# A change to a kernel

A Trainium2 kernel in Tile. Each change is traced through the code before it is run; then its result is given, and at the end why.

## The inputs

From the reference program:

~~~python
kernel_name = 'mk_conv_attn_hybrid_d4_conv_nhwc256_0fd46f'
~~~

The reference program's inputs, by name, type and shape:

~~~text
x: float32 [4, 32, 32, 256]
L0_conv_ln1_g: float32 [256]
L0_conv_ln1_b: float32 [256]
L0_conv_w_in: float32 [256, 512]
L0_conv_b_in: float32 [512]
L0_conv_conv_w: float32 [3, 3, 1, 512]
L0_conv_conv_b: float32 [512]
L0_conv_w_x: float32 [512, 144]
L0_conv_w_dt: float32 [16, 512]
L0_conv_dt_bias: float32 [512]
L0_conv_A_log: float32 [512, 64]
L0_conv_D_skip: float32 [512]
L0_conv_ln2_g: float32 [512]
L0_conv_ln2_b: float32 [512]
L0_conv_w_out: float32 [512, 256]
L0_conv_b_out: float32 [256]
L1_conv_w1: float32 [1, 1, 256, 128]
L1_conv_b1: float32 [128]
L1_conv_g1: float32 [128]
L1_conv_be1: float32 [128]
L1_conv_m1: float32 [128]
L1_conv_v1: float32 [128]
L1_conv_w2: float32 [3, 3, 4, 128]
L1_conv_b2: float32 [128]
L1_conv_g2: float32 [128]
L1_conv_be2: float32 [128]
L1_conv_m2: float32 [128]
L1_conv_v2: float32 [128]
L1_conv_w3: float32 [1, 1, 128, 256]
L1_conv_b3: float32 [256]
L2_attn_edge_index: int32 [2, 69632]
L2_attn_Wq: float32 [256, 256]
L2_attn_bq: float32 [256]
L2_attn_Wk: float32 [256, 256]
L2_attn_bk: float32 [256]
L2_attn_Wv: float32 [256, 256]
L2_attn_bv: float32 [256]
L2_attn_Wo: float32 [256, 256]
L2_attn_bo: float32 [256]
L2_attn_gamma: float32 [256]
L2_attn_beta: float32 [256]
L2_ffn_router_w: float32 [8, 256]
L2_ffn_w1: float32 [8, 256, 256]
L2_ffn_b1: float32 [8, 256]
L2_ffn_w2: float32 [8, 256, 256]
L2_ffn_b2: float32 [8, 256]
L3_attn_W_in: float32 [256, 1024]
L3_attn_b_in: float32 [1024]
L3_attn_W_conv: float32 [512, 512]
L3_attn_b_conv: float32 [512]
L3_attn_A_log: float32 [512, 16]
L3_attn_W_bc: float32 [512, 32]
L3_attn_b_bc: float32 [32]
L3_attn_W_dt: float32 [512, 512]
L3_attn_b_dt: float32 [512]
L3_attn_W_out: float32 [512, 256]
L3_attn_b_out: float32 [256]
L3_ffn_gate_w: float32 [256, 8]
L3_ffn_gate_b: float32 [8]
L3_ffn_W1: float32 [8, 256, 512]
L3_ffn_b1: float32 [8, 512]
L3_ffn_W2: float32 [8, 512, 256]
L3_ffn_b2: float32 [8, 256]
~~~

## The kernel

This version passes the check below. Parts that the changes do not touch are left out, as marked.

~~~python
from contextlib import ExitStack
from itertools import chain
# ... lines 3 to 9 stand in the diff
AF = mybir.ActivationFunctionType
ALU = mybir.AluOpType
AX = mybir.AxisListType
PSUM = bass.MemoryType.PSUM
DRAM = bass.MemoryType.DRAM
P = 128
NB = 4
L = 1024
TB = L // P
C = 256
DI = 512
DC = DI // P
# ... lines 22 to 27 stand in the diff
    ("front", 0, None), ("front", 1, None), ("front", 2, None), ("front", 3, None), ("middle", 0, (0, 0)),
    ("middle", 1, (0, 1)), ("middle", 2, (0, 2)), ("middle", 3, (0, 3)), ("last", 0, (3, 0)),
    ("last", 1, (3, 1)), ("last", 2, (3, 2)), ("last", 3, (3, 3)),
)
EARLY = 1
SAFE = 40.0
SCATTERED = 1
AHEAD = 12
LATEST = 5
DRAIN = 4
BETWEEN = 8
LEAD, LAG, TICKS = 0.0, 4.0, 2
VEC_PACKS = (
# ... lines 41 to 51 left out
    (("L2_ffn_b1", 16), ("L3_ffn_b1", 32)),
# ... lines 53 to 68 left out
def by_columns(per, fixed, of=0):
# ... lines 70 to 73 left out
class Metered:
    COST = {
# ... lines 76 to 83 left out
        "scalar": {"activation": by_columns(0.95, 0.18), "copy": by_columns(0.95, 0.18)},
        "gpsimd": {
            "tensor_tensor": by_columns(2.3, 0.06), "memset": by_columns(1.0, 0.1),
            "indirect_dma_start": lambda **_: 1.0,
# ... lines 88 to 91 left out
    def __getattr__(self, key):
        got = getattr(self.what, key)
        if self.name is None:
            return Metered(got, self.clock, key) if key in self.COST else got
        cost = self.COST[self.name].get(key)
        if cost is None:
            return got
        def run(*args, **kw):
            self.clock[self.name] += cost(*args, **kw)
            return got(*args, **kw)
        return run
class Wait(tuple):
    pass
END = object()
class Hybrid:
    def __init__(self, ctx, tc, a, out):
# ... lines 108 to 110 left out
        self.const = const = ctx.enter_context(tc.tile_pool(name="const", bufs=1))
        self.dram = ctx.enter_context(tc.tile_pool(name="dram", bufs=1, space=DRAM))
        self.ident = const.tile([P, P], F32, name="ident")
# ... lines 114 to 116 left out
        order = const.tile([P, NEXP], I32, name="order")
        nc.gpsimd.iota(order, pattern=[[-1, NEXP]], base=NEXP, channel_multiplier=0)
        self.order = const.tile([P, NEXP], F32, name="orderf")
# ... lines 120 to 124 left out
        self.x0 = const.tile([P, TB, C], F32, name="x0")
        nc.sync.dma_start(self.x0, self.image(a["x"].rearrange("b h w c -> (b h w) c"), 0))
        self.w_in0 = self.weight(const, "L0_conv_w_in", 2)
        self.vec = {}
        first = self.load_vectors(const, 0)
        for _ in self.norm(const, self.x0, TB, self.x0, "ln0"):
            pass
        with tc.tile_pool(name="vpsum", bufs=1, space=PSUM) as pp:
# ... lines 133 to 139 left out
    def keep(self, key, shape, dtype=F32):
        self.mem[key] = self.dram.tile(
            shape, dtype, name="_".join(str(k) for k in key)
        )
        return self.mem[key]
    def side_psum(self, pool):
        self.psum, self.turn = pool, 0
    def ps(self, name, shape=(P, 512), dtype=F32):
        self.turn += 1
        tag, bufs = (("s", 2), ("s", 2), ("acc", 1))[self.turn % 3]
        return self.psum.tile(list(shape), dtype, tag=tag, name=name, bufs=bufs)
    def pipe(self, items, *steps, cost=1.0, cut=False):
        items = list(items)
        for tick in range(len(items) + len(steps) - 1):
            for s in reversed(range(len(steps))):
                if 0 <= tick - s < len(items):
                    steps[s](items[tick - s])
                    if cut and s:
                        yield cost
            yield cost if tick < len(items) else 0.5
    def load_vectors(self, sp, n):
        nc, a, pack = self.nc, self.a, VEC_PACKS[n]
        rows = sum(k for _, k in pack)
# ... lines 163 to 175 left out
    def turn_vectors(self, n, stage, ps):
        rows = stage.shape[0]
# ... lines 178 to 184 left out
    def rows(self, name):
# ... lines 186 to 209 left out
    def norm(self, pool, src, n, out, tag):
        nc = self.nc
        mv = pool.tile([P, n, 2], F32, tag=tag + "_mv", name=tag + "_mv")
        def stats(j):
            st = pool.tile([P, 6], F32, tag=tag + "_st", name=tag + "_st", bufs=2)
            nc.vector.bn_stats(st, src[:, j, :])
            nc.vector.bn_aggr(mv[:, j, :], st)
        yield from self.pipe(range(n), stats, cost=0.8)
# ... lines 218 to 228 left out
    def turned(self, src, n, dst, gain=None):
        nc = self.nc
        def one(item):
            c, g = item
            ps = self.ps("ps_tr")
            for k in range(4):
                nc.tensor.transpose(
                    ps[:, k * P : (k + 1) * P], src[:, 4 * g + k, c * P : (c + 1) * P], self.ident
                )
            to = dst[:, c, g * 512 : (g + 1) * 512]
            if gain is None:
                nc.scalar.copy(to, ps)
            else:
                nc.scalar.activation(
                    to, ps, AF.Identity, bias=gain[1][:, c : c + 1], scale=gain[0][:, c : c + 1]
                )
        yield from self.pipe([(c, g) for c in range(2) for g in range(n // 4)], one, cost=0.8)
# ... lines 246 to 252 left out
    def mm(self, ps, w, src, chunks, cols):
        for k in range(chunks):
            self.nc.tensor.matmul(
                ps, lhsT=w(k), rhs=src[:, k, cols], start=(k == 0), stop=(k == chunks - 1)
            )
    def scan_setup(self, stage, name, n):
        nc, pool = self.nc, self.const
        G = P // n
# ... lines 261 to 269 left out
        for k, raw in raws.items():
            m = raw.shape[0]
            turned = stage.tile([m, P], F32, name=f"At{k}_" + name)
# ... lines 273 to 280 left out
        for s in range(3):
            rows = slice(32 * s, 32 * s + 32)
# ... lines 283 to 287 left out
        mine = stage.tile([P, G], F32, name="mine_" + name)
# ... lines 289 to 299 left out
    def scans(self, mp, psum):
        nc = self.nc
        units = []
        for scan in SCANS:
            G = P // self.states[scan[0]]
# ... lines 305 to 311 left out
        chunks, rows, waiting = {}, {}, []
# ... lines 313 to 317 left out
        def load_rows(scan):
            bct, n = self.mem["bc", *scan], self.states[scan[0]]
            both = mp.tile([P, 2, L], F32, tag="rows", name="rows", bufs=2)
# ... lines 321 to 363 left out
        def chunks_ahead(k, late=False):
            if not late and unit(k + AHEAD) and units[k + AHEAD][2:] == (0, 0, 0):
                waiting.append(k + AHEAD)
            while waiting:
# ... lines 368 to 374 left out
                chunk(waiting.pop(0))
# ... lines 376 to 385 left out
        def load(k):
            scan, d, c, i, j = units[k]
            n = self.states[scan[0]]
            G = P // n
# ... lines 390 to 395 left out
        def decay(k):
            scan, d, c, i, j = units[k]
            G = P // self.states[scan[0]]
# ... lines 399 to 402 left out
        def first(k):
# ... lines 404 to 407 left out
            G = P // self.states[scan[0]]
# ... lines 409 to 416 left out
        def pair(k):
# ... lines 418 to 425 left out
            for g in range(2):
                for j in range(2):
                    at = 32 * (2 * g + j)
# ... lines 429 to 483 left out
    def advance(self):
# ... lines 485 to 496 left out
        cost = next(self.stage, None)
# ... lines 498 to 500 left out
        if isinstance(cost, Wait):
            self.wait = tuple(cost)
        return cost
    def run(self):
# ... lines 505 to 508 left out
        with tc.tile_pool(name="scan", bufs=1) as mp, tc.tile_pool(
            name="scps", bufs=1, space=PSUM
        ) as psum, tc.tile_pool(name="sdps", bufs=1, space=PSUM) as side, tc.manual_schedule():
# ... lines 512 to 529 left out
    def steps(self, fp, key, w, src, chunks, bias, u, between=None):
# ... lines 531 to 534 left out
        got = {}
# ... lines 536 to 554 left out
        def add(item, by=nc.gpsimd):
            d, g = item
            r, e, one, l = got[item]
            nc.vector.scalar_tensor_tensor(e, one, -1.0, e, ALU.add, ALU.subtract)
            by.tensor_tensor(l, l, e, ALU.subtract)
            by.tensor_tensor(r, l, r, ALU.add)
            by.tensor_tensor(l, r, u[:, d, g * 512 : (g + 1) * 512], ALU.mult)
        def split(item):
# ... lines 563 to 565 left out
            X = fp.tile([P, 3, 512], BF16, tag="parts", name="parts", bufs=3)
            rest = tile2("x", 2)
# ... lines 568 to 571 left out
        def low(item, by=nc.gpsimd):
            rest, X = got[item]
            by.tensor_tensor(X[:, 2, :], rest, X[:, 1, :], ALU.subtract)
        def store(item):
            d, g = item
            _, X = got.pop(item)
# ... lines 578 to 582 left out
        items = [(d, g) for d in range(DC) for g in range(2)]
        if between is not None:
            ahead, items = items[:2], items[2:]
# ... lines 586 to 603 left out
        yield from self.pipe(items, project, add, split, low, store, cost=3.0)
    def prepare0(self, st):
        nc, vec = self.nc, self.vec
# ... lines 607 to 609 left out
        ps = self.ps("ps_b", (P, C))
# ... lines 611 to 625 left out
        ps = self.ps("ps_m", (P, C))
# ... lines 627 to 634 left out
    def front(self, b):
        nc, tc, vec = self.nc, self.tc, self.vec
        R, N = 16, 64
        key = (0, b)
        with tc.tile_pool(name=f"f{b}", bufs=1, side="right") as op:
# ... lines 640 to 643 left out
            with tc.tile_pool(name=f"fa{b}", bufs=1, side="right") as fp:
# ... lines 645 to 647 left out
                    x = fp.tile([P, TB, C], F32, name="x0")
# ... lines 649 to 699 left out
                            diag = fp.tile([P, 9, P], F32, tag="diag", name="diag", bufs=2)
# ... lines 701 to 737 left out
            with tc.tile_pool(name=f"fb{b}", bufs=1, side="right") as fp:
# ... lines 739 to 764 left out
    def image(self, flat, b):
        return flat[b * L : (b + 1) * L, :].rearrange("(j p) c -> p j c", p=P)
# ... lines 767 to 770 left out
    def back0(self, b, tb):
        nc, tc, vec = self.nc, self.tc, self.vec
        with tc.tile_pool(name=f"k{b}", bufs=1, side="right") as sp:
# ... lines 774 to 777 left out
            def fetch(d):
                nc.sync.dma_start(u[:, d, :], self.mem["u", 0, b, d])
                yield from self.scanned((0, b), [y[:, k, :] for k in range(DC)], d)
# ... lines 781 to 807 left out
            def stats(j):
                st = sp.tile([P, 6], F32, tag="b0st", name="b0st", bufs=2)
# ... lines 810 to 821 left out
            def add(j):
                nc.vector.scalar_tensor_tensor(
                    tb[:, j, :], got.pop(j)[:, :C], r[:, j : j + 1], tb[:, j, :], ALU.mult, ALU.add
                )
            yield from self.pipe(range(TB), project, add, cost=1.7)
    def prepare1(self, st):
        nc, vec = self.nc, self.vec
        G, CG = 32, 4
# ... lines 830 to 835 left out
        w2 = st.tile([P, 9, P], F32, name="w2")
# ... lines 837 to 864 left out
    def layer1(self, b, tb):
        nc, tc = self.nc, self.tc
        with tc.tile_pool(name=f"l1{b}", bufs=1, side="right") as fp:
            w1 = self.weight(fp, "L1_conv_w1", 2, self.a["L1_conv_w1"].rearrange("i j c m -> (i j c) m"))
            w3 = fp.tile([P, C], F32, name="w3")
            nc.sync.dma_start(w3, self.a["L1_conv_w3"].rearrange("i j c m -> (i j c) m"))
            w2 = fp.tile([P, 9, P], F32, name="w2_")
# ... lines 872 to 888 left out
            def conv(item):
# ... lines 890 to 902 left out
                if k == 8:
                    nc.scalar.activation(
                        h2[:, g * 512 : (g + 1) * 512], ps, AF.Relu,
                        bias=self.shift1[1], scale=self.scale1[1],
# ... lines 907 to 915 left out
            def add(j):
                tj = tb[:, 2 * j : 2 * j + 2, :]
                nc.vector.tensor_tensor(tj, got.pop(j), tj, ALU.add)
                nc.scalar.activation(tj, tj, AF.Relu)
            yield from self.pipe(range(TB // 2), up, add, cost=1.0)
    def mask_prepare(self):
# ... lines 922 to 924 left out
        full, rest = divmod(ne, P)
        self.mask = self.ctx.enter_context(
            tc.tile_pool(name="maskd", bufs=1, space=DRAM)
# ... lines 928 to 932 left out
        with tc.tile_pool(name="mprep", bufs=1) as mp:
            neg = mp.tile([P, 2048], F32, name="neg")
            nc.gpsimd.memset(neg, NEG)
            ends = mp.tile([P, 2, ne], F32, name="ends")
# ... lines 937 to 980 left out
            order = mp.tile([P, ne], F32, name="sorted")
            few = SCATTERS[0][1]
# ... lines 983 to 1011 left out
    def scatter(self):
        nc, tc = self.nc, self.tc
        ne = self.where.shape[1]
        def zeros(j):
            nc.gpsimd.indirect_dma_start(
                out=self.mask,
                out_offset=bass.IndirectOffsetOnAxis(ap=self.where[:, j : j + 1], axis=0),
                in_=self.zero,
                in_offset=None,
                bounds_check=L * L - 1,
                oob_is_err=False,
            )
        for i, (first, end) in enumerate(SCATTERS):
# ... lines 1025 to 1042 left out
    def prepare2(self, st):
        nc, vec = self.nc, self.vec
# ... lines 1045 to 1047 left out
        ps = self.ps("ps_bo", (P, C))
# ... lines 1049 to 1063 left out
        self.onesb = self.const.tile([P, P], BF16, name="onesb")
# ... lines 1065 to 1067 left out
    def attention(self, b, tb):
        nc, tc, vec = self.nc, self.tc, self.vec
        with tc.tile_pool(name=f"at{b}", bufs=1, side="right") as op:
# ... lines 1071 to 1079 left out
            with tc.tile_pool(name=f"aa{b}", bufs=1, side="right") as fp:
# ... lines 1081 to 1084 left out
                def project(item):
                    w, dst, bias, sc, c, g = item
# ... lines 1087 to 1092 left out
                yield from self.pipe(
# ... lines 1094 to 1100 left out
                    project, cost=1.7,
# ... lines 1102 to 1121 left out
            with tc.tile_pool(name=f"ab{b}", bufs=1, side="right") as fp:
                yield from self.shift(fp, qT, kT, mT, maskT, go, f"large{b}")
            with tc.tile_pool(name=f"ac{b}", bufs=1, side="right") as fp:
# ... lines 1125 to 1160 left out
    def finished(self, b, fp, tb, nh, att, xa, wo, tag=None):
# ... lines 1162 to 1184 left out
        ps = self.ps("ps_n3", (P, 2, 64))
# ... lines 1186 to 1196 left out
        with tc.If(go, preferred_fallthrough_block=True, label=label):
# ... lines 1198 to 1201 left out
    def row_max(self, fp, qT, kT, mT, mask):
# ... lines 1203 to 1206 left out
        got = {}
        yield 1.0
        def scores(item):
# ... lines 1210 to 1212 left out
            for i in range(2):
                rows = slice(64 * (hp % 2) + 32 * i, 64 * (hp % 2) + 32 * i + 32)
# ... lines 1215 to 1225 left out
        def largest(item):
            nb, hp, g = item
            two = got.pop(item)
# ... lines 1229 to 1231 left out
        yield from self.pipe(
            [(nb, hp, g) for nb in range(TB) for hp in range(4) for g in range(2)],
            scores, largest, cost=1.4,
        )
        m = fp.tile([P, TB, HEADS], F32, name="mneg")
        nc.vector.tensor_reduce(m, mx, AX.X, ALU.max, negate=True)
# ... lines 1238 to 1252 left out
        yield from self.pipe([(c, g) for c in range(2) for g in range(2)], turn, cost=0.8)
    def heads(self, fp, halves, qT, kT, v, maskT, mT):
        nc = self.nc
        got, acc = {}, {}
        def scores(step):
            nh, hp, kb = step
            qs = slice(nh * 512, (nh + 1) * 512)
            c, at = hp // 2, 64 * (hp % 2)
            alone = self.alone
            if alone:
                both = self.scan_psum.tile([P, 2, 512], F32, tag="x", name="ps_sx", bufs=2)
                two = [both[:, i, :] for i in range(2)]
            else:
                two = [self.psum.tile([P, 512], F32, tag="s", name="ps_sc", bufs=2) for _ in range(2)]
            rows = [slice(at + 32 * i, at + 32 * i + 32) for i in range(2)]
            for i in range(2):
                nc.tensor.matmul(
                    two[i], lhsT=kT[rows[i], c, kb * P : (kb + 1) * P], rhs=qT[rows[i], c, qs],
                    start=True, stop=False,
                )
            for i in range(2):
                nc.tensor.matmul(
                    two[i], lhsT=self.onesb[rows[i], :], rhs=mT[rows[i], c, qs],
# ... lines 1276 to 1278 left out
            for i in range(2):
                nc.tensor.matmul(
                    two[i], lhsT=self.identb, rhs=maskT[:, kb, qs], start=False, stop=True
                )
            if alone:
                nc.scalar.activation(p, both, AF.Exp)
                return
            for i in range(2):
                nc.scalar.activation(p[:, i, :], two[i], AF.Exp)
        def values(step):
            nh, hp, kb = step
            c, at = hp // 2, 64 * (hp % 2)
            if kb == 0:
                acc[0] = self.psum.tile([P, 512], F32, tag="acc", name="ps_at", bufs=1)
            p = got.pop(step)
# ... lines 1294 to 1301 left out
            if kb == TB - 1:
                raw, sums = halves[nh]
                nc.scalar.copy(raw[at : at + 64, c, :], acc[0][:64, :])
                nc.scalar.copy(sums[at : at + 64, c, :], acc[0][64:, :])
        return scores, values
    def projected(self, fp, nh, att, xa, wo, tag):
        nc = self.nc
        y = fp.tile([P, 4, C], F32, tag="y", name="y_at")
        got = {}
        def project(j):
            got[j] = ps = (
                self.psum.tile([P, 2, C], F32, tag=tag, name="ps_wo", bufs=2) if tag
                else self.ps("ps_wo", (P, 2, C))
# ... lines 1315 to 1322 left out
        def add(j):
            m = nh * 4 + 2 * j
            nc.vector.tensor_tensor(y[:, 2 * j : 2 * j + 2, :], got.pop(j), xa[:, m : m + 2, :], ALU.add)
        yield from self.pipe(range(2), project, add, cost=1.7)
        return y
    def normed(self, fp, tb, nh, y):
        nc = self.nc
        yield from self.norm(fp, y, 4, y, "lny")
        for j in range(0, 4, 2):
            yj, tj = y[:, j : j + 2, :], tb[:, nh * 4 + j : nh * 4 + j + 2, :]
            nc.gpsimd.tensor_tensor(yj, yj, self.gamma.unsqueeze(1).to_broadcast([P, 2, C]), ALU.mult)
# ... lines 1334 to 1336 left out
    def prepare_moe(self, st):
        nc, a = self.nc, self.a
        self.router, self.b2, raws = {}, {}, {}
        for which, router, b2 in (
            (2, "L2_ffn_router_w", "L2_ffn_b2"), (3, "L3_ffn_gate_w", "L3_ffn_b2")
        ):
            wr = self.const.tile([P, 2, NEXP], F32, name=f"wr{which}")
            if a[router].shape[0] == NEXP:
                raws[which] = st.tile([NEXP, C], F32, name=f"raw{which}")
                nc.sync.dma_start(raws[which], a[router])
            else:
                nc.sync.dma_start(wr, a[router].rearrange("(k p) e -> p k e", p=P))
            self.router[which] = wr
            self.b2[which] = self.const.tile([NEXP, C], F32, name=f"b2{which}")
            nc.sync.dma_start(self.b2[which], a[b2])
        self.gb = self.const.tile([P, NEXP], F32, name="gb")
        nc.sync.dma_start(
# ... lines 1354 to 1360 stand in the diff
                nc.tensor.transpose(
                    ps[:, k * NEXP : (k + 1) * NEXP], raw[:, k * P : (k + 1) * P],
                    self.ident[:NEXP, :NEXP],
                )
            nc.vector.tensor_copy(
                self.router[which].rearrange("p k e -> p (k e)"), ps[:, : 2 * NEXP]
            )
    def moe(self, which, b, tb, side="right", pause=False):
        nc, tc, a = self.nc, self.tc, self.a
        w1, w2, b1, hidden = (
            (a["L2_ffn_w1"], a["L2_ffn_w2"], self.vec["L2_ffn_b1"], 256) if which == 2
# ... lines 1372 to 1377 stand in the diff
            xT = (
                self.x0.rearrange("p (k j) c -> p k (j c)", k=2) if side == "left"
                else xp.tile([P, 2, L], F32, name="xTm")
# ... lines 1381 to 1390 stand in the diff
                we2 = op.tile([P, KH, C], F32, tag="we2", name="we2", bufs=2)
                nc.sync.dma_start(we2, w2[e].rearrange("(k p) n -> p k n", p=P))
                return we1, we2
            if not pause:
                begin()
            with tc.tile_pool(name=f"mg{which}{b}", bufs=1, side=side) as gp:
                xn = gp.tile([P, TB, C], F32, name="xnm")
                yield from self.norm(gp, tb, TB, xn, "lnm")
                self.passed.add(("normed", b))
                yield from self.turned(xn, TB, xT)
                lg = gp.tile([P, TB, NEXP], F32, name="lg")
                ps = self.ps("ps_lg", (P, TB, NEXP))
                for j in range(TB):
                    for k in range(2):
                        nc.tensor.matmul(
                            ps[:, j, :], lhsT=xT[:, k, j * P : (j + 1) * P],
                            rhs=self.router[which][:, k, :], start=(k == 0), stop=(k == 1),
                        )
                self.passed.add(("logits", b))
                yield 3.0
                if which == 2:
                    nc.vector.tensor_copy(lg, ps)
                else:
                    nc.vector.tensor_tensor(
                        lg, ps, self.gb.unsqueeze(1).to_broadcast([P, TB, NEXP]), ALU.add
                    )
                yield 0.5
                if which == 2:
                    for j in range(0, TB, 2):
# ... lines 1420 to 1427 stand in the diff
                    for k in range(4):
                        nc.tensor.transpose(
                            ps[:NEXP, k * P : (k + 1) * P], cw[:, 4 * g + k, :], self.ident
                        )
                    nc.scalar.copy(cT[:, g * 512 : (g + 1) * 512], ps[:NEXP, :])
                yield from self.pipe(range(2), turn, cost=0.8)
                got = {}
                def last(j):
                    got[j] = ps = self.ps("ps_b2", (P, 2, C))
                    for i in range(2):
                        m = 2 * j + i
                        nc.tensor.matmul(
                            ps[:, i, :], lhsT=cT[:, m * P : (m + 1) * P], rhs=self.b2[which],
                            start=True, stop=True,
                        )
                def add(j):
                    tj = tb[:, 2 * j : 2 * j + 2, :]
                    nc.vector.tensor_tensor(tj, got.pop(j), tj, ALU.add)
                yield from self.pipe(range(TB // 2), last, add, cost=1.0)
            if pause:
# ... lines 1448 to 1453 stand in the diff
                kind, e, g, i = item
                we1, we2 = weights[e]
                if kind == "h":
                    if i == 0:
                        hidden_of[e, g] = op.tile([P, KH, 512], F32, tag="h", name="h_m", bufs=2)
                        if g == 1 and e + 1 < NEXP:
                            weights[e + 1] = expert_weights(e + 1)
                    got[item] = ps = self.ps("ps_h")
                    self.mm(
                        ps, lambda k: we1[:, k, i * P : (i + 1) * P], xT, 2,
                        slice(g * 512, (g + 1) * 512),
                    )
                    return
                h = hidden_of[e, g]
                got[item] = ps = self.ps("ps_e", (P, 2, C))
                if beside:
                    got[item] = ps, op.tile([P, 2, C], F32, tag="ym", name="y_m", bufs=2)
                for s in range(2):
                    m = 2 * i + s
                    for f in range(KH):
                        nc.tensor.matmul(
                            ps[:, s, :], lhsT=h[:, f, m * P : (m + 1) * P], rhs=we2[:, f, :],
                            start=(f == 0), stop=(f == KH - 1),
                        )
            def two(item):
                kind, e, g, i = item
                if kind == "h":
                    nc.scalar.activation(
                        hidden_of[e, g][:, i, :], got.pop(item), AF.Gelu,
                        bias=b1[:, e * KH + i : e * KH + i + 1],
                    )
                    return
                if beside:
                    ps, y = got[item]
                    for s in range(2):
                        m = 4 * g + 2 * i + s
                        nc.scalar.activation(y[:, s, :], ps[:, s, :], AF.Copy, scale=cw[:, m, e : e + 1])
                    return
                ps = got.pop(item)
                for s in range(2):
                    m = 4 * g + 2 * i + s
                    nc.vector.scalar_tensor_tensor(
                        tb[:, m, :], ps[:, s, :], cw[:, m, e : e + 1], tb[:, m, :],
                        ALU.mult, ALU.add,
                    )
            def three(item):
                kind, e, g, i = item
                if kind == "h":
                    return
                m = 4 * g + 2 * i
                tj = tb[:, m : m + 2, :]
                nc.gpsimd.tensor_tensor(tj, tj, got.pop(item)[1], ALU.add)
            items = []
            blocks = [(e, g) for e in range(NEXP) for g in range(2)]
            for n in range(len(blocks) + 1):
                if n < len(blocks):
                    items += [("h", *blocks[n], i) for i in range(KH)]
                if n:
# ... lines 1512 to 1518 stand in the diff
            return gp.tile(full, F32, tag=tag, name=tag)
        def tile2(tag):
            return gp.tile([P, TB], F32, tag=tag, name=tag)
        def wide(x):
            return x.unsqueeze(2).to_broadcast(full)
        mx = tile2("r_mx")
        nc.vector.tensor_reduce(mx, lg, AX.X, ALU.max)
        nc.vector.tensor_tensor(lg, lg, wide(mx), ALU.subtract)
        nc.scalar.activation(lg, lg, AF.Exp)
        yield 0.5
        sm = tile2("r_sm")
        nc.vector.tensor_reduce(sm, lg, AX.X, ALU.add)
        nc.vector.reciprocal(sm, sm)
        nc.vector.tensor_tensor(lg, lg, wide(sm), ALU.mult)
        yield 0.5
# ... lines 1534 to 1540 stand in the diff
            )
            nc.vector.tensor_reduce(top, hot, AX.X, ALU.max)
            nc.vector.tensor_tensor(hot, hot, wide(top), ALU.is_equal)
            return hot
        one = best(lg, "r_one")
        yield 0.8
        rest = tile3("r_rest")
# ... lines 1548 to 1555 stand in the diff
            nc.vector.reciprocal(sm, sm)
            nc.vector.tensor_tensor(cw, cw, wide(sm), ALU.mult)
        yield 0.5
    def front3(self, b, tb):
        nc, tc, vec = self.nc, self.tc, self.vec
        N = 16
        key = (3, b)
        with tc.tile_pool(name=f"g{b}", bufs=1, side="right") as op:
            u = op.tile([P, DC, L], F32, name="u3")
            w_dt = self.weight(op, "L3_attn_W_dt", DC)
            w_bc = self.weight(op, "L3_attn_W_bc", DC)
            bbc = op.tile([2 * N, 1], F32, name="bbc")
            nc.sync.dma_start(bbc, self.a["L3_attn_b_bc"].rearrange("(p o) -> p o", o=1))
            with tc.tile_pool(name=f"ga{b}", bufs=1, side="right") as fp:
                xm = fp.tile([P, DC, L], F32, name="xm")
                w_cv = self.weight(fp, "L3_attn_W_conv", DC)
                with tc.tile_pool(name=f"gb{b}", bufs=1, side="right") as ip:
                    w_in = self.weight(ip, "L3_attn_W_in", 2)
                    xn = ip.tile([P, TB, C], F32, name="xn3")
                    xT = ip.tile([P, 2, L], F32, name="xT3")
                    yield from self.norm(ip, tb, TB, xn, "ln3")
                    yield from self.turned(xn, TB, xT)
                    nc.sync.dma_start(self.keep(("t", b), [P, TB, C]), tb)
                    def main(item):
                        d, g = item
                        cols = slice(g * 512, (g + 1) * 512)
                        ps = self.ps("ps_p3")
                        self.mm(ps, lambda k: w_in[:, k, d * P : (d + 1) * P], xT, 2, cols)
                        nc.scalar.activation(
                            xm[:, d, cols], ps, AF.Identity, bias=vec["L3_attn_b_in"][:, d : d + 1]
                        )
                    halves = [(d, g) for d in range(DC) for g in range(2)]
                    yield from self.pipe(halves, main, cost=1.7)
                    got = {}
                    def gate(item):
                        got[item] = ps = self.ps("ps_g3")
                        d, g = item
                        self.mm(
                            ps, lambda k: w_in[:, k, DI + d * P : DI + (d + 1) * P], xT, 2,
                            slice(g * 512, (g + 1) * 512),
                        )
                    def silu(item):
# ... lines 1598 to 1601 left out
                        for g in range(2):
                            nc.scalar.activation(
                                x[:, g * 512 : (g + 1) * 512], got.pop((d, g)), AF.Silu,
                                bias=vec["L3_attn_b_in"][:, DC + d : DC + d + 1],
                            )
                        got[d] = x
                    def store(item):
# ... lines 1609 to 1611 left out
                        nc.sync.dma_start(self.keep(("gate", b, d), [P, L]), got.pop(d))
                    yield from self.pipe(halves, gate, silu, store, cost=1.7)
                def conv(item):
                    got[item] = ps = self.ps("ps_c3")
                    d, g = item
                    self.mm(
                        ps, lambda k: w_cv[:, k, d * P : (d + 1) * P], xm, DC,
                        slice(g * 512, (g + 1) * 512),
                    )
                def silu(item):
# ... lines 1622 to 1624 left out
                    for g in range(2):
                        nc.scalar.activation(
                            u[:, d, g * 512 : (g + 1) * 512], got.pop((d, g)), AF.Silu,
                            bias=vec["L3_attn_b_conv"][:, d : d + 1],
                        )
                yield from self.pipe(halves, conv, silu, cost=3.4)
            with tc.tile_pool(name=f"gc{b}", bufs=1, side="right") as fp:
                last = b == NB - 1
# ... lines 1633 to 1636 left out
                def low(g):
                    cols = slice(g * 512, (g + 1) * 512)
                    ps = self.ps("ps_x3")
                    self.mm(ps[: 2 * N, :], lambda k: w_bc[:, k, :], u, DC, cols)
                    nc.scalar.activation(bct[:, cols], ps[: 2 * N, :], AF.Identity, bias=bbc)
# ... lines 1642 to 1650 left out
    def back3(self, b, tb, side="right", pause=False):
        nc, tc = self.nc, self.tc
        with tc.tile_pool(name=f"h{b}", bufs=1, side=side) as sp:
# ... lines 1654 to 1664 left out
            def fetch(d):
                nc.sync.dma_start(gate[d], self.mem["gate", b, d])
                yield from self.scanned((3, b), y, d)
            def gated(d):
                for g in range(2):
                    cols = slice(g * 512, (g + 1) * 512)
                    nc.gpsimd.tensor_tensor(y[d][:, cols], y[d][:, cols], gate[d][:, cols], ALU.mult)
                    yield 0.8
            yield 1.0
            yield from fetch(0)
# ... lines 1675 to 1681 left out
            for d in range(1, DC):
                yield from fetch(d)
# ... lines 1684 to 1690 left out
            def project(j):
                got[j] = ps = self.ps("ps_o3", (P, 2, C))
# ... lines 1693 to 1699 left out
            def add(j):
                tj = tb[:, 2 * j : 2 * j + 2, :]
                nc.vector.tensor_tensor(tj, got.pop(j), tj, ALU.add)
            if pause:
                for blocks, starts, ends in (
                    ((0,), "heads", "projected"), ((1, 2), "projected", "normed"),
                    ((3,), "logits", "routed"),
                ):
                    yield from self.until(starts, NB - 1)
# ... lines 1709 to 1711 left out
                    yield from self.until(ends, NB - 1)
# ... lines 1713 to 1715 left out
            else:
                yield from self.pipe(range(TB // 2), project, add, cost=3.4)
# ... lines 1718 to 1720 left out
    def setup(self):
        with self.tc.tile_pool(name="prep", bufs=1) as st:
            masks = self.mask_prepare()
            next(masks)
            stages = [self.load_vectors(st, n) for n in (1, 2)]
            self.tables = {}
            tables = [
                self.scan_setup(st, name, n) for name, n in (("L0_conv_A_log", 64), ("L3_attn_A_log", 16))
# ... lines 1729 to 1738 left out
            yield from masks
        self.sorted = True
        yield from self.scatter()
    def prepare(self):
        with self.tc.tile_pool(name="prepb", bufs=1, side="right") as st:
            parts = [
                part(st)
                for part in (self.prepare0, self.prepare1, self.prepare2, self.prepare_moe)
            ]
            for part in parts:
                next(part)
# ... lines 1750 to 1756 stand in the diff
            tb = tp.tile([P, TB, C], F32, name="tb")
            yield from self.back0(b, tb)
            yield from self.layer1(b, tb)
            if b < NB - 1:
                yield from self.attention(b, tb)
                yield from self.moe(2, b, tb)
            else:
                self.other = self.ahead(b - 1, "left", self.scan_pool)
                main = chain(self.attention(b, tb), self.moe(2, b, tb))
                yield from self.rest((yield from self.beside(main, self.other)))
            yield from self.front3(b, tb)
# ... lines 1768 to 1770 left out
    def beside(self, main, other, begin=lambda: True):
        held = None
        for cost in main:
            yield cost
# ... lines 1775 to 1780 left out
            elif isinstance(more, Wait):
# ... lines 1782 to 1787 left out
    def rest(self, other):
        for more in other or ():
            if more is END:
                return
            yield more
    def ahead(self, b, side, pool=None):
        with ExitStack() as stack:
            if pool is None:
                pool = stack.enter_context(self.tc.tile_pool(name=f"e{b}", bufs=2, side=side))
            tb = pool.tile([P, TB, C], F32, tag="rows", name="tb_rows", bufs=2 if pool is self.scan_pool else 1)
            yield from self.back3(b, tb, side, pool is self.scan_pool)
# ... lines 1799 to 1806 stand in the diff
            yield from self.beside(before, self.other)
            return
        if b == NB - 1:
            for more in self.other:
                if more is not END:
                    yield more
            return
        with self.tc.tile_pool(name=f"e{b}", bufs=1, side="right") as tp:
            tb = tp.tile([P, TB, C], F32, name="tb")
            yield from self.back3(b, tb)
            yield from self.moe(3, b, tb)
            self.nc.sync.dma_start(self.image(self.out, b), tb)
# ... lines 1819 to 1823 left out
_INS = [
# ... lines 1825 to 1834 left out
    "L3_attn_b_out", "L3_ffn_gate_w", "L3_ffn_gate_b", "L3_ffn_W1", "L3_ffn_b1", "L3_ffn_W2",
    "L3_ffn_b2",
]
def kernel(**inputs):
    import numpy as np
    import concourse.bacc as bacc
    from concourse.bass_utils import run_bass_kernel_spmd
    nc = bacc.Bacc("TRN2", target_bir_lowering=False, num_devices=1)
    arrays, aps = {}, {}
    for name in _INS:
        x = np.ascontiguousarray(inputs[name])
        arrays[f"in_{name}_dram"] = x
        aps[name] = nc.dram_tensor(
            f"in_{name}_dram", x.shape, mybir.dt.from_np(x.dtype), kind="ExternalInput"
        ).ap()
    out = nc.dram_tensor("out_0_dram", (NB, 32, 32, C), F32, kind="ExternalOutput").ap()
# ... lines 1851 to 1853 left out
    return r.results[0]["out_0_dram"]
~~~

## The check

Each version is built for the chip and then run in the instruction-level simulator with its race detector on. The run must end, and the outputs must be finite and agree with the reference within bounds. A version can fail by a data race, a semaphore race, a deadlock, NaN or inf, wrong values, a read of memory that it has not written, or a refusal by the build. The simulator fills memory that was never written with NaN and refuses most reads of bytes that still belong to an earlier tile. Tile gives a tile its slot at its first write; tiles of one tag take their slots in the order in which the code first writes them, while other ready work may be reordered; a deadlock over slots is found when the kernel is built. The race detector takes semaphore waits and drains, with what follows from them, as order. Queue order serves between TensorE's matmuls and transposes, except in the row-tile case below; on another engine it does not order a compute instruction's write after an earlier compute instruction's read, whatever the distance. It also counts as data races, when nothing orders them, two engines on one PSUM bank and 32-partition quadrant, reads included; two matmuls from different row tiles of one tiling mode into one bank and quadrant; and two Pool instructions in which different Q7 cores both read or both write the same 16 partitions, the cores being counted from each operand's start partition. A wait on an engine's compute instruction covers its earlier compute instructions. Most reads of SBUF or PSUM bytes last written under another tensor's name are refused, padding included.

## Change 1, to the kernel above

~~~diff
--- before.py
+++ after.py
@@ -3,7 +3,8 @@
 import concourse.bass as bass
 import concourse.tile as tile
 from concourse import mybir
-from concourse.masks import make_block_diagonal, make_identity
+from concourse.bass_types import dram_disjoint_views
+from concourse.masks import make_block_diagonal, make_identity, make_upper_triangular
 F32 = mybir.dt.float32
 BF16 = mybir.dt.bfloat16
 I32 = mybir.dt.int32
@@ -22,6 +23,8 @@
 HEADS, HD = 8, 32
 NEXP = 8
 NEG = -1.0e30
+FEW = 256
+PILES = (2 * L + NEXP * (FEW - 1)) // FEW
 SCATTERS = ((0, 64), (64, 96), (96, 160), (160, 288), (288, 544))
 SCANS = ((0, 0), (0, 1), (3, 0), (0, 2), (3, 1), (0, 3), (3, 2), (3, 3))
 STAGES = (
@@ -1354,7 +1357,22 @@
             self.gb, a["L3_ffn_gate_b"].rearrange("(o e) -> o e", o=1).to_broadcast([P, NEXP])
         )
         self.bout3 = self.rows("L3_attn_b_out")
+        self.earlier = self.const.tile([P, P], BF16, name="earlier")
+        make_upper_triangular(nc, self.earlier, diag=False)
+        count = st.tile([P, PILES], I32, name="counti")
+        nc.gpsimd.iota(count, pattern=[[1, PILES]], base=0, channel_multiplier=0)
+        self.count = self.const.tile([P, PILES], F32, name="count")
+        self.one8 = self.const.tile([P, NEXP], F32, name="one8")
+        zeros = st.tile([P, 2, C], F32, name="zeros")
+        nc.gpsimd.memset(zeros, 0.0)
+        self.piled = self.keep(("piled",), [PILES * FEW, C])
         yield
+        nc.vector.tensor_copy(self.count, count)
+        nc.vector.memset(self.one8, 1.0)
+        for t in range(PILES):
+            nc.sync.dma_start(self.pile(self.piled, t), zeros)
+            if t % 3 == 2:
+                yield
         for which, raw in raws.items():
             ps = self.ps("ps_r", (P, C))
             for k in range(2):
@@ -1372,6 +1390,7 @@
             else (a["L3_ffn_W1"], a["L3_ffn_W2"], self.vec["L3_ffn_b1"], 512)
         )
         KH = hidden // P
+        few = which == 3 and b >= NB - 2
         beside = b < (NB - 1 if which == 2 else NB - 2)
         with ExitStack() as stack:
             xp = stack.enter_context(tc.tile_pool(name=f"mx{which}{b}", bufs=1, side=side))
@@ -1381,10 +1400,12 @@
             )
             cw = xp.tile([P, TB, NEXP], F32, name="cw")
             weights, op = {}, None
+            spots = self.spots(xp) if few else None
             def begin():
                 nonlocal op
                 op = stack.enter_context(tc.tile_pool(name=f"m{which}{b}", bufs=1, side=side))
-                weights[0] = expert_weights(0)
+                if not few:
+                    weights[0] = expert_weights(0)
             def expert_weights(e):
                 we1 = op.tile([P, 2, hidden], F32, tag="we1", name="we1", bufs=2)
                 nc.sync.dma_start(we1, w1[e].rearrange("(k p) n -> p k n", p=P))
@@ -1420,8 +1441,10 @@
                         tj = tb[:, j : j + 2, :]
                         nc.gpsimd.tensor_tensor(tj, tj, xn[:, j : j + 2, :], ALU.add)
                         yield 0.6
-                yield from self.route(gp, lg, cw, which == 2)
+                yield from self.route(gp, lg, cw, which == 2, spots)
                 self.passed.add(("routed", b))
+                if few:
+                    yield from self.places(gp, xn, cw, *spots)
                 cT = gp.tile([NEXP, L], F32, name="cT")
                 def turn(g):
                     ps = self.ps("ps_ct")
@@ -1448,6 +1471,9 @@
                 yield END
                 begin()
             self.passed.add(("route", b))
+            if few:
+                yield from self.piles(op, b, tb, *spots)
+                return
             hidden_of = {}
             got = {}
             def one(item):
@@ -1512,7 +1538,203 @@
                     items += [("o", *blocks[n - 1], i) for i in range(2)]
             steps = (one, two, three) if beside else (one, two)
             yield from self.pipe(items, *steps, cost=2.6 if which == 2 else 3.4)
-    def route(self, gp, lg, cw, renorm):
+    def pile(self, rows, t):
+        return rows[t * FEW : (t + 1) * FEW, :].rearrange("(i p) c -> p i c", p=P)
+    def spots(self, xp):
+        picks = xp.tile([P, 2, TB, NEXP], F32, name="picks")
+        slot = xp.tile([P, 2, TB], I32, name="slot")
+        share = xp.tile([P, 2, TB], F32, name="share")
+        whose = xp.tile([P, PILES], I32, name="whose")
+        bias = xp.tile([P, PILES, 4], F32, name="bias")
+        return picks, slot, share, whose, bias
+    def places(self, gp, xn, cw, picks, slot, share, whose, bias):
+        nc = self.nc
+        both = gp.tile([P, TB, NEXP], BF16, name="bothb")
+        nc.vector.tensor_tensor(both, picks[:, 0], picks[:, 1], ALU.add)
+        ps = self.ps("ps_rk", (P, TB + 1, NEXP))
+        for j in range(TB):
+            nc.tensor.matmul(
+                ps[:, j, :], lhsT=self.earlier, rhs=both[:, j, :], start=True, stop=(j == 0)
+            )
+            for k in range(j):
+                nc.tensor.matmul(
+                    ps[:, j, :], lhsT=self.onesb, rhs=both[:, k, :], start=False, stop=(k == j - 1)
+                )
+        for j in range(TB):
+            nc.tensor.matmul(
+                ps[:, TB, :], lhsT=self.onesb, rhs=both[:, j, :], start=(j == 0), stop=(j == TB - 1)
+            )
+        yield 2.0
+        part = gp.tile([P, 2, TB, NEXP], F32, name="part")
+        nc.vector.tensor_tensor(
+            part, picks, cw.unsqueeze(1).to_broadcast([P, 2, TB, NEXP]), ALU.mult
+        )
+        nc.vector.tensor_reduce(share, part, AX.X, ALU.add)
+        over = gp.tile([P, NEXP, L // FEW], F32, name="over")
+        limits = gp.tile([P, L // FEW], F32, name="limits")
+        nc.vector.tensor_scalar(limits, self.count[:, : L // FEW], float(FEW), None, ALU.mult)
+        n = [P, NEXP, L // FEW]
+        nc.vector.tensor_tensor(
+            over, ps[:, TB, :].unsqueeze(2).to_broadcast(n), limits.unsqueeze(1).to_broadcast(n),
+            ALU.is_gt,
+        )
+        piles, ends, first = (gp.tile([P, NEXP], F32, name=x) for x in ("piles", "ends", "first"))
+        nc.vector.tensor_reduce(piles, over, AX.X, ALU.add)
+        nc.vector.tensor_tensor_scan(ends, self.one8, piles, 0.0, ALU.mult, ALU.add)
+        nc.vector.tensor_tensor(first, ends, piles, ALU.subtract)
+        at = gp.tile([P, TB, NEXP], F32, name="at")
+        nc.vector.scalar_tensor_tensor(
+            at, first.unsqueeze(1).to_broadcast([P, TB, NEXP]), float(FEW), ps[:, :TB, :],
+            ALU.mult, ALU.add,
+        )
+        nc.vector.tensor_tensor(
+            part, picks, at.unsqueeze(1).to_broadcast([P, 2, TB, NEXP]), ALU.mult
+        )
+        spot = gp.tile([P, 2, TB], F32, name="spot")
+        nc.vector.tensor_reduce(spot, part, AX.X, ALU.add)
+        nc.vector.tensor_copy(slot, spot)
+        yield 1.0
+        views = dram_disjoint_views(self.piled, 2 * TB)
+        for j in range(TB):
+            for c in range(2):
+                nc.gpsimd.indirect_dma_start(
+                    out=views[2 * j + c],
+                    out_offset=bass.IndirectOffsetOnAxis(ap=slot[:, c, j : j + 1], axis=0),
+                    in_=xn[:, j, :], in_offset=None, bounds_check=PILES * FEW - 1, oob_is_err=False,
+                )
+            if j == 0:
+                n = [P, PILES, NEXP]
+                mine = gp.tile(n, F32, name="mine")
+                nc.vector.tensor_tensor(
+                    mine, ends.unsqueeze(1).to_broadcast(n), self.count.unsqueeze(2).to_broadcast(n),
+                    ALU.is_le,
+                )
+                expert = gp.tile([P, PILES], F32, name="expert")
+                nc.vector.tensor_reduce(expert, mine, AX.X, ALU.add)
+                nc.vector.tensor_scalar(expert, expert, float(NEXP - 1), None, ALU.min)
+                nc.vector.tensor_copy(whose, expert)
+                nc.vector.tensor_scalar(expert, expert, -1.0, float(NEXP), ALU.mult, ALU.add)
+                nc.vector.tensor_tensor(
+                    mine, expert.unsqueeze(2).to_broadcast(n), self.order.unsqueeze(1).to_broadcast(n),
+                    ALU.is_equal,
+                )
+                m = [P, PILES, 4, NEXP]
+                own = gp.tile(m, F32, name="own")
+                nc.vector.tensor_tensor(
+                    own, mine.unsqueeze(2).to_broadcast(m),
+                    self.vec["L3_ffn_b1"].rearrange("p (e i) -> p i e", i=4).unsqueeze(1).to_broadcast(m),
+                    ALU.mult,
+                )
+                nc.vector.tensor_reduce(bias, own, AX.X, ALU.add)
+            if j % 2:
+                yield 0.5
+    def piles(self, op, b, tb, picks, slot, share, whose, bias):
+        nc = self.nc
+        w1, w2 = self.a["L3_ffn_W1"], self.a["L3_ffn_W2"]
+        results = self.keep(("results", b), [PILES * FEW, C])
+        reuse = self.x0.rearrange("p (k j) c -> p k j c", k=4)
+        rows, weights, turned, hidden, got = {}, {}, {}, {}, {}
+        def fetch(t):
+            if t < PILES:
+                rows[t] = x = op.tile([P, 2, C], F32, tag="rows", name="rows_m", bufs=3)
+                nc.sync.dma_start(x, self.pile(self.piled, t))
+        def layer(i, t):
+            if t < PILES:
+                e = nc.sync.value_load(whose[:1, t : t + 1], min_val=0, max_val=NEXP - 1)
+                w = op.tile([P, (2, 4)[i], (4 * P, C)[i]], F32, tag=f"we{i}", name=f"we{i}", bufs=2)
+                nc.sync.dma_start(
+                    w, (w1, w2)[i][bass.ds(e, 1)].rearrange("o (k p) n -> p (o k) n", p=P)
+                )
+                weights[i, t] = w
+        def one(item):
+            kind, t, i = item
+            if kind == "t":
+                x = rows.pop(t)
+                got[item] = ps = self.ps("ps_gx", (P, 2, FEW))
+                for c in range(2):
+                    for k in range(2):
+                        nc.tensor.transpose(
+                            ps[:, c, k * P : (k + 1) * P], x[:, k, c * P : (c + 1) * P], self.ident
+                        )
+            elif kind == "h":
+                we1, x = weights[0, t], turned[t]
+                if i == 0:
+                    hidden[t] = op.tile([P, 4, FEW], F32, tag="h", name="h_m", bufs=2)
+                got[item] = ps = self.ps("ps_h", (P, 2, FEW))
+                for k in range(2):
+                    f = 2 * i + k
+                    self.mm(
+                        ps[:, k, :], lambda k: we1[:, k, f * P : (f + 1) * P], x, 2, slice(0, FEW)
+                    )
+            else:
+                we2, h = weights[1, t], hidden[t]
+                if i == 0:
+                    got["o", t] = self.ps("ps_e", (P, 2, C))
+                ps = got["o", t]
+                for f in range(4):
+                    nc.tensor.matmul(
+                        ps[:, i, :], lhsT=h[:, f, i * P : (i + 1) * P], rhs=we2[:, f, :],
+                        start=(f == 0), stop=(f == 3),
+                    )
+        def two(item):
+            kind, t, i = item
+            if kind == "t":
+                fetch(t + 2)
+                turned[t] = reuse[:, t % 2].rearrange("p j c -> p (j c)").rearrange(
+                    "p (k n) -> p k n", k=2
+                )
+                nc.scalar.copy(turned[t], got.pop(item))
+            elif kind == "h":
+                ps = got.pop(item)
+                for k in range(2):
+                    f = 2 * i + k
+                    nc.scalar.activation(
+                        hidden[t][:, f, :], ps[:, k, :], AF.Gelu, bias=bias[:, t, f : f + 1]
+                    )
+                if i == 1:
+                    layer(0, t + 2)
+            elif i == 1:
+                y = reuse[:, 2 + t % 2]
+                ps = got.pop(("o", t))
+                if b == NB - 1:
+                    nc.vector.tensor_copy(y, ps)
+                else:
+                    nc.scalar.copy(y, ps)
+                nc.sync.dma_start(self.pile(results, t), y)
+                layer(1, t + 2)
+        items = []
+        for t in range(PILES + 2):
+            def have(kind, n, i):
+                if 0 <= n < PILES:
+                    items.append((kind, n, i))
+            have("t", t, 0)
+            have("h", t - 1, 0)
+            have("o", t - 2, 0)
+            have("h", t - 1, 1)
+            have("o", t - 2, 1)
+        for t in range(2):
+            fetch(t)
+            for i in range(2):
+                layer(i, t)
+        yield 0.5
+        yield from self.pipe(items, one, two, cost=1.7)
+        def gather(j):
+            got[j] = x = op.tile([P, 2, C], F32, tag="rows", name="rows_m", bufs=3)
+            for c in range(2):
+                nc.gpsimd.indirect_dma_start(
+                    out=x[:, c, :], out_offset=None, in_=results,
+                    in_offset=bass.IndirectOffsetOnAxis(ap=slot[:, c, j : j + 1], axis=0),
+                    bounds_check=PILES * FEW - 1, oob_is_err=False,
+                )
+        def add(j):
+            x = got.pop(j)
+            for c in range(2):
+                nc.vector.scalar_tensor_tensor(
+                    tb[:, j, :], x[:, c, :], share[:, c, j : j + 1], tb[:, j, :], ALU.mult, ALU.add
+                )
+            nc.sync.dma_start(self.image(self.out, b)[:, j, :], tb[:, j, :])
+        yield from self.pipe(range(TB), gather, lambda j: None, add, cost=2.0)
+    def route(self, gp, lg, cw, renorm, spots=None):
         nc = self.nc
         full = [P, TB, NEXP]
         def tile3(tag):
@@ -1534,7 +1756,7 @@
         def best(probs, tag):
             top = tile2(tag + "_m")
             nc.vector.tensor_reduce(top, probs, AX.X, ALU.max)
-            hot = tile3(tag)
+            hot = spots[0][:, int(tag == "r_two")] if spots else tile3(tag)
             nc.vector.tensor_tensor(hot, probs, wide(top), ALU.is_equal)
             nc.vector.tensor_tensor(
                 hot, hot, self.order.unsqueeze(1).to_broadcast(full), ALU.mult
@@ -1548,8 +1770,8 @@
         nc.vector.scalar_tensor_tensor(rest, one, -2.0, lg, ALU.mult, ALU.add)
         two = best(rest, "r_two")
         yield 0.8
-        nc.vector.tensor_tensor(one, one, two, ALU.add)
-        nc.vector.tensor_tensor(cw, lg, one, ALU.mult)
+        nc.vector.tensor_tensor(rest, one, two, ALU.add)
+        nc.vector.tensor_tensor(cw, lg, rest, ALU.mult)
         if renorm:
             nc.vector.tensor_reduce(sm, cw, AX.X, ALU.add)
             nc.vector.tensor_scalar(sm, sm, 1e-12, None, ALU.max)
@@ -1750,7 +1972,7 @@
                 yield 0.5
             for part in parts:
                 for _ in part:
-                    pass
+                    yield 1.0
                 yield 3.0
     def middle(self, b):
         with self.tc.tile_pool(name=f"t{b}", bufs=1, side="right") as tp:
@@ -1799,8 +2021,9 @@
             if pool is self.scan_pool:
                 yield from self.until("route", NB - 1)
             yield from self.moe(3, b, tb, side, True)
-            self.nc.sync.dma_start(self.image(self.out, b), tb)
-            yield 1.0
+            if b < NB - 2:
+                self.nc.sync.dma_start(self.image(self.out, b), tb)
+                yield 1.0
     def last(self, b):
         if b == NB - 2:
             self.other, before = self.ahead(b + 1, "right"), self.other
~~~

### Trace

1. The diff, hunk by hunk:
   - Imports: `dram_disjoint_views`, `make_upper_triangular`.
   - Constants: FEW = 256, PILES = (2048 + 8·255)//256 = 15.
   - `prepare_moe`: const tiles `earlier`, `count`, `one8`; stage tiles `count`, `zeros`; DRAM tensor `piled`, 3840 rows of 256, zeroed by 15 DMAs.
   - `moe`: flag `few` for layer 3, images 2 and 3; `spots` tiles; no dense weight prefetch; `places` after routing; `piles` after the pause.
   - New methods `pile`, `spots`, `places`, `piles`: PSUM through `ps`, tags `rows`, `we0`, `we1`, `h`, DRAM `results`, and reuse of `x0`.
   - `route`: the picks go to `spots[0]`, and the sum goes to `rest`.
   - `prepare` yields inside its loop; `ahead` skips the whole-image store for images 2 and 3.

2. Is 15 piles enough? The eight counts sum to 2048, and the sum of ceil(n/256) is at most floor((2048 + 8·255)/256) = 15. An expert holds at most 1024 rows, as one token's two picks differ, so the four limits 0, 256, 512, 768 in `over` count its piles exactly. The largest slot is below 3840. This closes.

3. Are ranks right? For a strict upper triangle as `lhsT`, column m sums rows k < m. Block j adds `onesb` times earlier blocks. Group 0 has start and stop on one matmul; group j starts with `earlier` and stops at k = j−1. All nine groups share one bank (288 bytes). The Trainium skill's page on PSUM says that a start clears the bank's written-bits but not its data. Groups run one after another, so finished sums stay. `onesb` is allocated in `prepare2`; its fill lies in omitted lines, so its value is taken from its name only. Counts fit fp32.

4. Engine operands. `over` and `at` each have one PSUM input and one SBUF input on VectorE, which may take one from PSUM. `own` has free dimensions 15, 4, 8, three besides the partition. `part` likewise has 2, 8, 8. `both` is bf16 holding 0 or 1. The reductions write fp32. All SBUF inputs start at partition 0. No refusal is visible here.

5. Does the expert lookup work? `ends` is the running sum of `piles`; `mine` counts ends ≤ t, giving e, capped at 7. Then 8 − e is compared with `order`, which the iota sets to 8 − index. Bias index e·4 + i matches the old `e * KH + i`. An unused pile gets expert 7 and finite rows.

6. `route`: `best(rest)` reads `rest` before `nc.vector.tensor_tensor(rest, one, two, ALU.add)` overwrites it, so the same `cw` results. `one` and `two` now survive as `picks`. For other images `hot` remains a `tile3`. This closes.

7. Tags in `piles`. `rows` has three slots: fetch(0), fetch(1), then fetch(t+2) in `two` of t, after the transposes of t. At t = 0 slot 2 is free; at t = 1, fetch(3) waits for the transposes of pile 0, already issued. `we0`: `layer(0, t+2)` follows h of t; `we1` follows o of t; two slots each. `h`: hidden[t+2] takes hidden[t]'s slot. In round r the order is t_r, h_{r−1,0}, o_{r−2,0}, h_{r−1,1}, o_{r−2,1}; hidden[r−1] takes the slot of hidden[r−3], whose last read was in round r−1. No cycle.

8. PSUM rotation. `ps` cycles s, s, acc. "o" i=0 allocates and i=1 finishes two items later, with h(t−1,1) between. The allocations between the o tile's first write and its copy number at most two from this stream, plus any from a stream beside it. Every tile's reader is issued within a few ticks, but a second stream may reuse the tag before the o tile's readers are traced. The lines that interleave streams (1775–1787) are omitted, so this stays open, as a lesser risk.

9. SBUF: `op` takes 6 + 8 + 8 + 8 = 30 KiB, against 8 + 8 + 16 = 32 KiB before. `gp` grows by about 3 to 4 KiB of small tiles. The total cannot be formed.

10. `x0` reuse. Image 2 uses side "left", whose `xT` is `x0`; its last read is the logits, before `piles` writes `x0`. Image 3 writes `x0` only after `yield END`. The final stage of image 3 resumes from END in `last(NB - 1)`, so image 2's writes precede, if `beside` holds at END.

11. `piled` is one tensor for both images: `self.keep(("piled",), ...)`, while `results` is keyed by b. Does image 3 scatter before image 2 has read? Image 2 scatters in `places`, reaches END, and `rest` returns at END in `middle(3)`. Then `last(2)` runs `yield from self.beside(before, self.other)`: `before` is image 2's `piles`, `self.other` is `ahead(3)`, which runs `back3`, norm, `route` and also `places` before its own END. `begin` defaults to True, so nothing printed holds it back.

12. Count image 2's reads. Round 0 gives 1 item, round 1 gives 3, rounds 2 to 14 give 5 each. Item ("t",12) is at index 4 + 10·5 = 54, and its `two`, a tick later, issues `fetch(14)`. Pile 14 is therefore read about 55 ticks into the stream. The reads are not front-loaded; only two piles are fetched ahead.

13. Count image 3's yields before its first scatter: `back3` 1, gated 8, project pipe 5; norm about 10, `turned` 4, then 2, route 5, places 2; about 37 plus what `scanned` and the lines left out of `back3` yield. One step per main step puts the scatter near tick 40 to 50, before `fetch(14)`, if those lines left out add few. Then `fetch` of a late pile comes later in program order than image 3's scatters, and Tile orders it after them: image 2 would get image 3's rows, finite and wrong.

14. Could waits on scan (3,3) delay image 3? It starts after `front3(3)`, and `last(0)` and `last(1)`, each with 96 dense items costed 3.4, come before `last(2)`. The scan is probably finished by then. The pacing lines are omitted, so this is likely, not certain.

15. Does `dram_disjoint_views` keep the read-after-write edge from the scatters to `self.pile(self.piled, t)`? A row lands anywhere in `piled`, so a pile read needs all 16 scatters. The helper's body is not printed; the Trainium skill does not say. A race remains possible, but an API for this purpose would plausibly order against the whole tensor.

16. `value_load` reads `whose` on SP after VectorE wrote it in `places`; the range 0 to 7 is enforced by the min. Gathers read `results`, whose 15 stores are earlier in order. Per-block output stores replace the removed one; image 3's output is also written by `piles`.

17. Weighing: routing arithmetic, slots and engine rules close. The riskiest change is the single `piled` shared by image 2's late fetches and image 3's early scatters; no printed line orders the scatters after `fetch(14)`, and the steps counted, less the lines left out, put them before it. Next come the disjoint views and the interleaved PSUM tags. The forecast is wrong values in image 2, with a pass if unseen pacing delays image 3.

Verdict before the run: it gives wrong values (chance of passing: 42 in 100).

### Result

The version deadlocked.

~~~text
DeadlockException: Deadlock detected!
Tile ps_dt_35647 (needed by I-35648, InstMatmult from kernel.py::104) is waiting for a slot of tag 'acc' of pool 'sdps' (bufs=1); all of that tag's slots are held by ps_e_35509.
If the tiles on a line above must be live at the same time, raise bufs= for their tag or give some of them another tag.
  line 2074, in kernel: with tile.TileContext(nc) as tc:
~~~

## Trying a fix

Step 8 names this risk: `ps_e_35509` is opened at "o" i = 0 and copied after i = 1. `ps_dt_35647`, the other stream's, needs the one `acc` slot. Each half needs its own promptly closed tile.

~~~diff
--- before.py
+++ after.py
@@ -1669,10 +1669,8 @@
             else:
                 we2, h = weights[1, t], hidden[t]
-                if i == 0:
-                    got["o", t] = self.ps("ps_e", (P, 2, C))
-                ps = got["o", t]
+                got[item] = ps = self.ps("ps_e", (P, C))
                 for f in range(4):
                     nc.tensor.matmul(
-                        ps[:, i, :], lhsT=h[:, f, i * P : (i + 1) * P], rhs=we2[:, f, :],
+                        ps, lhsT=h[:, f, i * P : (i + 1) * P], rhs=we2[:, f, :],
                         start=(f == 0), stop=(f == 3),
                     )
@@ -1694,13 +1692,14 @@
                 if i == 1:
                     layer(0, t + 2)
-            elif i == 1:
+            else:
                 y = reuse[:, 2 + t % 2]
-                ps = got.pop(("o", t))
+                ps = got.pop(item)
                 if b == NB - 1:
-                    nc.vector.tensor_copy(y, ps)
+                    nc.vector.tensor_copy(y[:, i, :], ps)
                 else:
-                    nc.scalar.copy(y, ps)
-                nc.sync.dma_start(self.pile(results, t), y)
-                layer(1, t + 2)
+                    nc.scalar.copy(y[:, i, :], ps)
+                if i == 1:
+                    nc.sync.dma_start(self.pile(results, t), y)
+                    layer(1, t + 2)
         items = []
         for t in range(PILES + 2):
@@ -1718,5 +1717,8 @@
                 layer(i, t)
         yield 0.5
-        yield from self.pipe(items, one, two, cost=1.7)
+        def whole(item):
+            one(item)
+            two(item)
+        yield from self.pipe(items, whole, cost=1.7)
         def gather(j):
             got[j] = x = op.tile([P, 2, C], F32, tag="rows", name="rows_m", bufs=3)
~~~

Each PSUM tile of `piles` is now allocated, written and read before the generator yields, so no other stream's tile can come between its write and its reader. A round takes five side tiles instead of four, each within one bank. SBUF is unchanged. The shared `piled`, the disjoint views and the reuse of `x0` remain untested, because the deadlock came first; they hold the chance near one half. Chance of passing: 57 in 100.

The patched version passed the check.

The run confirms that no deadlock over slots remains and that the outputs agree; the patched version was not run on a chip. The patch cures the fault and keeps the piles. "Each half needs its own promptly closed tile" is too strong: both halves in one item could share a tile. `whole` gives up the one-tick lag between matmuls and readers and was not tested alone. `ps_rk` still crosses `yield 2.0`, fully written.

## Why change 1 failed

The rule is `(("s", 2), ("s", 2), ("acc", 1))[self.turn % 3]` on one shared counter: the third allocation after an `acc` tile needs its slot. The `ps_e` tile stayed open over three yields, half written over the first two, with one `ps_h` allocation of its own, so two foreign ones sufficed. That ScalarE's copy of `ps_e` stood behind the readers of `ps_dt` in the written order is inferred, as the lines that interleave the streams are left out. Before the change, the dense `one` wrote its whole `ps_e` tile in one item, and `two` read it one tick later.

On a chip. The build stops while the instructions are being ordered, so no program exists and nothing reaches a chip.

The trace in hindsight. Step 8 reached the place and left it as "a lesser risk". Its bound of two was true but loose: between the first write and the copy this stream allocates once, `ps_h`, because `pipe` runs `two` before `one` in each tick. The missing number was three yields, two of them with half the tile unwritten, against one and none for the dense `ps_e` tile. The printed `beside(before, self.other)`, with `turned` allocating in its ticks, already showed a second user of the counter.

Steps 11 to 13 suspected the shared `piled`, and step 17 ranked it first. The patched version still has that single tensor and passes, so the predicted wrong values do not appear there. Step 11 also assumed that image 2's `piles` begins only in `last`; a `ps_e` tile live beside `ps_dt` makes an earlier start likely, which would undo step 13's tick comparison.

Step 7's "No cycle" holds for the SBUF tags only. Step 17's statement that the slots close was too wide: the PSUM slots had been left open in step 8, and they are what failed.

To carry over. When a change keeps a PSUM tile from a shared rotating allocator open over several pipeline items, count the yields and allocations from its first write to its last read, including those of generators run beside it, against the allocations until its tag's slots come round again.
